# First version of a fused layernorm, cross-attention and quantised FFN kernel: five engine programs with hand-placed semaphores, a software-pipelined attention loop and reused SBUF regions

A Trainium2 kernel in raw Bass, reviewed for correctness before it was run.

## The reference

~~~python
import numpy as np
import jax
import jax.numpy as jnp
def _softmax(x, axis=-1):
    return jax.nn.softmax(x, axis=axis)
def _gelu(x):
    return jax.nn.gelu(x, approximate=True)
def _silu(x):
    return jax.nn.silu(x)
def _sigmoid(x):
    return jax.nn.sigmoid(x)
def _layernorm(x, axis=-1, eps=1e-05):
    m = jnp.mean(x, axis=axis, keepdims=True)
    v = jnp.var(x, axis=axis, keepdims=True)
    return (x - m) / jnp.sqrt(v + eps)
def _scatter_add(tgt, idx, src, axis=0):
    return tgt.at[idx].add(src)
def _segment_sum(src, seg, n):
    return jax.ops.segment_sum(src, seg, n)
kernel_name = 'mk_xattn_ffn_d1_seqx_r8_a7a450'
def setup_inputs(seed: int=0):
    np.random.seed(seed)
    _w = jnp.asarray
    def _rec_inputs():
        import jax
        import jax.numpy as jnp
        _rk = jax.random.key(seed)
        x = -0.0003929 + 0.9999 * jax.random.normal(jax.random.fold_in(_rk, 1), (16, 128, 256), jnp.float32)
        _lenS = 128 - jax.random.randint(jax.random.fold_in(_rk, 7), (16,), 0, max(1, 128 // 4) + 1, jnp.int32)
        _lenS2 = 128 - jax.random.randint(jax.random.fold_in(_rk, 8), (16,), 0, max(1, 128 // 4) + 1, jnp.int32)
        _ctx_1024P = jax.random.normal(jax.random.fold_in(_rk, 11), (16, 16, 128), jnp.float32)
        _ctx_1024c = jax.random.dirichlet(jax.random.fold_in(_rk, 511), 0.3 * jnp.ones((16,), jnp.float32), (16, 128))
        _ctx_1024t = jnp.einsum('bsk,bkd->bsd', _ctx_1024c, _ctx_1024P)
        _ctx_1024t = _ctx_1024t * jax.lax.rsqrt(jnp.mean(jnp.square(_ctx_1024t)) + 1e-12) * 0.953939
        ctx_1024 = 0.000227908 + 0.99994 * (_ctx_1024t + 0.3 * jax.random.normal(jax.random.fold_in(_rk, 611), (16, 128, 128), jnp.float32))
        return (x, ctx_1024)
    x, ctx_1024 = _rec_inputs()
    def _L0_xattn_setup():
        import jax, jax.numpy as jnp
        import numpy as np
        EPS = 1e-05
        def rmsnorm(x, g, eps=EPS):
            var = jnp.mean(jnp.square(x), axis=-1, keepdims=True)
            return x * jax.lax.rsqrt(var + eps) * g
        key = jax.random.key(seed)
        ks = jax.random.split(key, 8)
        B, Sq, Skv = (2, 512, 64)
        dim, cdim, H, D = (256, 128, 16, 128)
        inner = H * D
        s = lambda f: 1.0 / np.sqrt(f)
        return {'hidden_states': jax.random.normal(ks[0], (B, Sq, dim), jnp.float32), 'encoder_hidden_states': jax.random.normal(ks[1], (B, Skv, cdim), jnp.float32), 'Wq': jax.random.normal(ks[2], (dim, inner), jnp.float32) * s(dim), 'Wk': jax.random.normal(ks[3], (cdim, inner), jnp.float32) * s(cdim), 'Wv': jax.random.normal(ks[4], (cdim, inner), jnp.float32) * s(cdim), 'Wo': jax.random.normal(ks[5], (inner, dim), jnp.float32) * s(inner), 'gq': jnp.ones((D,), jnp.float32), 'gk': jnp.ones((D,), jnp.float32)}
    _L0_xattn_all = _L0_xattn_setup()
    _L0_xattn_in = {k: v for k, v in _L0_xattn_all.items() if k in ('Wq', 'Wk', 'Wv', 'Wo', 'gq', 'gk')}
    del _L0_xattn_all
    def _L0_ffn_setup():
        import jax, jax.numpy as jnp
        import numpy as np
        EPS = 1e-05
        RMS_EPS = 1e-06
        def activation_quant(x, num_bits=8):
            qn = -2 ** (num_bits - 1)
            qp = 2 ** (num_bits - 1) - 1
            xf = x.astype(jnp.float32)
            s = qp / jnp.clip(jnp.max(jnp.abs(xf), axis=-1, keepdims=True), EPS, None)
            return (jnp.clip(jnp.round(xf * s), qn, qp) / s).astype(x.dtype)
        def weight_quant(w):
            wf = w.astype(jnp.float32)
            s = 1.0 / jnp.clip(jnp.mean(jnp.abs(wf)), EPS, None)
            return (jnp.clip(jnp.round(wf * s), -1.0, 1.0) / s).astype(w.dtype)
        def bit_linear(x, w):
            qx = x + jax.lax.stop_gradient(activation_quant(x) - x)
            qw = w + jax.lax.stop_gradient(weight_quant(w) - w)
            return jnp.einsum('bsh,oh->bso', qx, qw)
        def rms_norm(x, weight, eps=RMS_EPS):
            xf = x.astype(jnp.float32)
            var = jnp.mean(xf * xf, axis=-1, keepdims=True)
            return weight * (xf * jax.lax.rsqrt(var + eps)).astype(x.dtype)
        key = jax.random.key(seed)
        k1, k2, k3, k4 = jax.random.split(key, 4)
        B, S, H, I = (2, 256, 256, 1024)
        scale = 1.0 / np.sqrt(H)
        return {'x': jax.random.normal(k1, (B, S, H), dtype=jnp.float32), 'w_gate': jax.random.normal(k2, (I, H), dtype=jnp.float32) * scale, 'w_up': jax.random.normal(k3, (I, H), dtype=jnp.float32) * scale, 'w_down': jax.random.normal(k4, (H, I), dtype=jnp.float32) * (1.0 / np.sqrt(I)), 'ln_weight': jnp.ones((I,), dtype=jnp.float32)}
    _L0_ffn_all = _L0_ffn_setup()
    _L0_ffn_in = {k: v for k, v in _L0_ffn_all.items() if k in ('w_gate', 'w_up', 'w_down', 'ln_weight')}
    del _L0_ffn_all
    return {'x': x, 'ctx_1024': ctx_1024, 'L0_xattn_Wq': _L0_xattn_in['Wq'], 'L0_xattn_Wk': _L0_xattn_in['Wk'], 'L0_xattn_Wv': _L0_xattn_in['Wv'], 'L0_xattn_Wo': _L0_xattn_in['Wo'], 'L0_xattn_gq': _L0_xattn_in['gq'], 'L0_xattn_gk': _L0_xattn_in['gk'], 'L0_ffn_w_gate': _L0_ffn_in['w_gate'], 'L0_ffn_w_up': _L0_ffn_in['w_up'], 'L0_ffn_w_down': _L0_ffn_in['w_down'], 'L0_ffn_ln_weight': _L0_ffn_in['ln_weight']}
def reference(x, ctx_1024, L0_xattn_Wq, L0_xattn_Wk, L0_xattn_Wv, L0_xattn_Wo, L0_xattn_gq, L0_xattn_gk, L0_ffn_w_gate, L0_ffn_w_up, L0_ffn_w_down, L0_ffn_ln_weight):
    import jax
    import jax.numpy as jnp
    def _L0_xattn_ref(hidden_states, encoder_hidden_states, Wq, Wk, Wv, Wo, gq, gk):
        import jax, jax.numpy as jnp
        import numpy as np
        EPS = 1e-05
        def rmsnorm(x, g, eps=EPS):
            var = jnp.mean(jnp.square(x), axis=-1, keepdims=True)
            return x * jax.lax.rsqrt(var + eps) * g
        B, Sq, _ = hidden_states.shape
        Skv = encoder_hidden_states.shape[1]
        D = gq.shape[0]
        H = Wq.shape[1] // D
        scale = 1.0 / np.sqrt(D)
        q = (hidden_states @ Wq).reshape(B, Sq, H, D)
        k = (encoder_hidden_states @ Wk).reshape(B, Skv, H, D)
        v = (encoder_hidden_states @ Wv).reshape(B, Skv, H, D)
        q = rmsnorm(q, gq)
        k = rmsnorm(k, gk)
        scores = jnp.einsum('bqhd,bkhd->bhqk', q, k) * scale
        attn = jax.nn.softmax(scores, axis=-1)
        out = jnp.einsum('bhqk,bkhd->bqhd', attn, v)
        out = out.reshape(B, Sq, H * D)
        return out @ Wo
    def _L0_ffn_ref(x, w_gate, w_up, w_down, ln_weight):
        import jax, jax.numpy as jnp
        import numpy as np
        EPS = 1e-05
        RMS_EPS = 1e-06
        def activation_quant(x, num_bits=8):
            qn = -2 ** (num_bits - 1)
            qp = 2 ** (num_bits - 1) - 1
            xf = x.astype(jnp.float32)
            s = qp / jnp.clip(jnp.max(jnp.abs(xf), axis=-1, keepdims=True), EPS, None)
            return (jnp.clip(jnp.round(xf * s), qn, qp) / s).astype(x.dtype)
        def weight_quant(w):
            wf = w.astype(jnp.float32)
            s = 1.0 / jnp.clip(jnp.mean(jnp.abs(wf)), EPS, None)
            return (jnp.clip(jnp.round(wf * s), -1.0, 1.0) / s).astype(w.dtype)
        def bit_linear(x, w):
            qx = x + jax.lax.stop_gradient(activation_quant(x) - x)
            qw = w + jax.lax.stop_gradient(weight_quant(w) - w)
            return jnp.einsum('bsh,oh->bso', qx, qw)
        def rms_norm(x, weight, eps=RMS_EPS):
            xf = x.astype(jnp.float32)
            var = jnp.mean(xf * xf, axis=-1, keepdims=True)
            return weight * (xf * jax.lax.rsqrt(var + eps)).astype(x.dtype)
        h = jax.nn.silu(bit_linear(x, w_gate)) * bit_linear(x, w_up)
        h = rms_norm(h, ln_weight)
        return bit_linear(h, w_down)
    x = x + _L0_xattn_ref(_layernorm(x, axis=-1), ctx_1024, L0_xattn_Wq, L0_xattn_Wk, L0_xattn_Wv, L0_xattn_Wo, L0_xattn_gq, L0_xattn_gk)
    x = x + _L0_ffn_ref(_layernorm(x, axis=-1), L0_ffn_w_gate, L0_ffn_w_up, L0_ffn_w_down, L0_ffn_ln_weight)
    return x
_drawn_inputs = setup_inputs
def setup_inputs(seed=0):
    import zlib
    import numpy as np
    out = dict(_drawn_inputs(seed))
    spreads = {'L0_xattn_gq': (1.0, 0.2), 'L0_xattn_gk': (1.0, 0.2), 'L0_ffn_ln_weight': (1.0, 0.2)}
    factors = {}
    for name, (base, spread) in spreads.items():
        noise = np.random.default_rng([zlib.crc32(name.encode()), seed]).standard_normal(out[name].shape)
        drawn = base * np.exp(spread * noise) if base else spread * noise
        out[name] = jnp.asarray(drawn.astype(out[name].dtype))
    for name, factor in factors.items():
        out[name] = (out[name] * factor).astype(out[name].dtype)
    return out
~~~

## The kernel

A first version; none has passed the check yet.

The kernel computes the whole block, layernorm, cross-attention with RMS-normed q and k, residual, layernorm, BitNet-style FFN and residual, with activations resident in SBUF. Attention operands are split into high and low fp16 parts, so that three fp16 matmuls stand in for one fp32 matmul, and Wv·Wo is folded per head into `As`. Attention runs as a software pipeline over 64 (batch, head-group) items, with each stage at a fixed lag. The FFN rounds weights and activations with the 1.5·2^23 constant and reuses the attention buffers.

~~~python
from contextlib import ExitStack
import concourse.bass as bass
from concourse import mybir
from concourse.alu_op_type import AluOpType as ALU
F32 = mybir.dt.float32
F16 = mybir.dt.float16
ACT = mybir.ActivationFunctionType
AX_X = mybir.AxisListType.X
ABSMAX = bass.bass_isa.ReduceOp.absmax
RADD = bass.bass_isa.ReduceOp.add
P = 128
B, SQ, DM = 16, 128, 256
SKV, CD = 128, 128
H, D = 16, 128
INNER = H * D
FF = 1024
KT = DM // P
G, HG = 4, 4
GW = HG * D
NT = B * G
FJ = FF // P
ATT_EPS = 1e-5
LN_EPS = 1e-5
Q_EPS = 1e-5
RMS_EPS = 1e-6
TINY = 1e-15
ROUND = 12582912.0
TOP = 4096.0
H_SCALE = 256.0
Q_SHIFT = 2.0 ** -13
SQ_SHIFT = 2.0 ** -21
K_SCALE = 256.0
P_SCALE = 32768.0
O_SHIFT = 2.0 ** -12
AT_SSQ, AT_TK, AT_S, AT_TP, AT_O, AT_E = 1, 2, 3, 5, 6, 7
LAST = AT_E
def build_program(nc, x, ctx, ctxT, wq, wk, wvT, wo, gq, gk, wgT, wuT, wdT, lnw, out):
    stack = ExitStack()
    with stack:
        def sb(name, shape, dt=F32):
            return stack.enter_context(nc.sbuf_tensor(name, shape, dt))
        def pb(name, shape, dt=F32):
            return stack.enter_context(nc.psum_tensor(name, shape, dt))
        def sem(name):
            return stack.enter_context(nc.semaphore(name))
        xs = sb("xs", [P, B, DM])
        hT = sb("hT", [P, 2, KT, B * SQ], F16)
        wqs = sb("wqs", [P, 2, KT, INNER], F16)
        wks = sb("wks", [P, 2, INNER], F16)
        cTs = sb("cTs", [P, 2, B * SKV], F16)
        cs = sb("cs", [P, 2, B, CD], F16)
        As = sb("As", [P, 2, H, DM], F16)
        stage = sb("stage", [P, 6144])
        wq_f = stage[:, 0:KT * INNER].rearrange("p (k n) -> p k n", k=KT)
        wk_f = stage[:, KT * INNER:6144]
        A_f = stage[:, 0:H * DM].rearrange("p (h n) -> p h n", h=H)
        cT_f = sb("cT_f", [P, B * SKV])
        c_f = sb("c_f", [P, B, CD])
        wvo = sb("wvo", [P, 6144])
        wvT_f = wvo[:, 0:H * CD].rearrange("p (h c) -> p h c", h=H)
        wo_f = wvo[:, H * CD:6144].rearrange("p (h n) -> p h n", h=H)
        ident = sb("ident", [P, P], F16)
        ones = sb("ones", [P, 2], F16)
        gqk = sb("gqk", [P, 2])
        st6 = sb("st6", [P, B, 6])
        mv = sb("mv", [P, B, 2])
        hf = sb("hf", [P, 2, DM])
        hs = sb("hs", [P, 2, 2, DM], F16)
        rstd = sb("rstd", [P, B])
        negh = sb("negh", [P, 16])
        amax = sb("amax", [P, 4])
        gmax = sb("gmax", [P, 4])
        scl = sb("scl", [P, 4])
        amaxA = sb("amaxA", [P, 1])
        gmaxA = sb("gmaxA", [P, 1])
        sclA = sb("sclA", [P, 1])
        gg = sb("gg", [P, 1])
        gcol = sb("gcol", [P, 1])
        epsq = sb("epsq", [P, 1])
        epsk = sb("epsk", [P, 1])
        mulq = sb("mulq", [P, 1])
        osc = sb("osc", [P, 1])
        tmp = sb("tmp", [P, 8])
        ksq = wvo[:, 0 * 2 * GW:1 * 2 * GW].rearrange("p (s n) -> p s n", s=2)
        kss = sb("kss", [P, 2, HG])
        kse = sb("kse", [P, 2, HG])
        rk = sb("rk", [P, 2, HG])
        kn = wvo[:, 1 * 2 * GW:2 * 2 * GW].rearrange("p (s n) -> p s n", s=2)
        khl = sb("khl", [P, 2, 2, GW], F16)
        kT = sb("kT", [P, 2, 2, GW], F16)
        qhl = sb("qhl", [P, 4, 2, GW], F16)
        qsq = wvo[:, 2 * 2 * GW:3 * 2 * GW].rearrange("p (s n) -> p s n", s=2)
        qshl = sb("qshl", [P, 2, 2, GW], F16)
        qse = sb("qse", [P, 2, HG])
        rq = sb("rq", [P, 4, HG])
        smax = sb("smax", [P, 2, HG])
        nbias = sb("nbias", [P, 2, HG])
        pe = wvo[:, 3 * 2 * GW:4 * 2 * GW].rearrange("p (s n) -> p s n", s=2)
        psm = sb("psm", [P, 2, HG])
        rinv = sb("rinv", [P, 2, HG])
        pn = wvo[:, 4 * 2 * GW:5 * 2 * GW].rearrange("p (s n) -> p s n", s=2)
        phl = sb("phl", [P, 2, 2, GW], F16)
        pT = sb("pT", [P, 2, 2, GW], F16)
        ohl = sb("ohl", [P, 2, 2, GW], F16)
        KB = pb("KB", [P, GW])
        QB = pb("QB", [P, GW])
        SB = pb("SB", [P, GW])
        OB = pb("OB", [P, GW])
        TK = pb("TK", [P, 2 * GW], F16)
        TP = pb("TP", [P, 2 * GW], F16)
        EB = pb("EB", [P, 512])
        MB = pb("MB", [P, 512])
        x_in = sem("x_in")
        wq_in = sem("wq_in")
        wk_in = sem("wk_in")
        cT_in = sem("cT_in")
        c_in = sem("c_in")
        wvo_in = sem("wvo_in")
        g_in = sem("g_in")
        ffn_in = sem("ffn_in")
        consts = sem("consts")
        chain = sem("chain")
        pchain = sem("pchain")
        stats = sem("stats")
        rstd_ok = sem("rstd_ok")
        amax_ok = sem("amax_ok")
        gmax_ok = sem("gmax_ok")
        scales_ok = sem("scales_ok")
        h_ok = sem("h_ok")
        hhi_ok = sem("hhi_ok")
        hlo_ok = sem("hlo_ok")
        hT_ps = sem("hT_ps")
        hT_ok = sem("hT_ok")
        w_hi = sem("w_hi")
        w_lo = sem("w_lo")
        A_ps = sem("A_ps")
        A_cp = sem("A_cp")
        Amax_ok = sem("Amax_ok")
        AgM_ok = sem("AgM_ok")
        Ascl_ok = sem("Ascl_ok")
        A_hi = sem("A_hi")
        A_lo = sem("A_lo")
        k_ps = sem("k_ps")
        ksq_ok = sem("ksq_ok")
        kred = sem("kred")
        kss_ok = sem("kss_ok")
        rk_ok = sem("rk_ok")
        kn_ok = sem("kn_ok")
        khi_ok = sem("khi_ok")
        klo_ok = sem("klo_ok")
        kT_ps = sem("kT_ps")
        kT_ok = sem("kT_ok")
        q_ps = sem("q_ps")
        qhi_ok = sem("qhi_ok")
        qlo_ok = sem("qlo_ok")
        qsq_ok = sem("qsq_ok")
        qslo_ok = sem("qslo_ok")
        ssq_ps = sem("ssq_ps")
        qse_ok = sem("qse_ok")
        rq_ok = sem("rq_ok")
        s_ps = sem("s_ps")
        smax_ok = sem("smax_ok")
        nb_ok = sem("nb_ok")
        exp_ok = sem("exp_ok")
        rinv_ok = sem("rinv_ok")
        pn_ok = sem("pn_ok")
        phi_ok = sem("phi_ok")
        plo_ok = sem("plo_ok")
        pT_ps = sem("pT_ps")
        pT_ok = sem("pT_ok")
        o_ps = sem("o_ps")
        ohi_ok = sem("ohi_ok")
        olo_ok = sem("olo_ok")
        e_ps = sem("e_ps")
        x1_ok = sem("x1_ok")
        absum = sb("absum", [P, 3])
        gsum = sb("gsum", [P, 3])
        wmean = sb("wmean", [P, 3])
        winv = sb("winv", [P, 3])
        roundc = sb("roundc", [P, 1])
        wgq = cTs[:, :, :].rearrange("p a (k n) -> p (a k) n", k=2)[:, 0:2, :]
        wuq = cTs[:, :, :].rearrange("p a (k n) -> p (a k) n", k=2)[:, 2:4, :]
        wdq = wks[:, 0, :].rearrange("p (j n) -> p j n", j=FJ)
        wr = wqs[:, :, :, :].rearrange("p a k n -> p (a k n)").bitcast(F32)
        lnr = hT[:, 0, 0, :].bitcast(F32)
        fx = sb("fx", [P, 2, DM])
        fxr = sb("fxr", [P, 2, DM])
        fxq = sb("fxq", [P, 2, DM], F16)
        fxT = sb("fxT", [P, 2, KT, P], F16)
        fmv = sb("fmv", [P, 2, 2])
        fs6 = sb("fs6", [P, 2, 6])
        frs = sb("frs", [P, 2, 1])
        fam = sb("fam", [P, 2, 1])
        fsc = sb("fsc", [P, 2, 8])
        frr = sb("frr", [P, 2, 1])
        buf = wvo
        sil = buf[:, 0:1024]
        junk = buf[:, 1024:2048]
        hh = buf[:, 2048:4096].rearrange("p (s n) -> p s n", s=2)
        hw = buf[:, 4096:6144].rearrange("p (s n) -> p s n", s=2)
        hr = stage[:, 0:2048].rearrange("p (s n) -> p s n", s=2)
        hq = stage[:, 2048:3072].bitcast(F16).rearrange("p (s n) -> p s n", s=2)
        hqT = stage[:, 3072:4096].bitcast(F16).rearrange("p (s j n) -> p s j n", s=2, j=FJ)
        fo = stage[:, 4096:4608].rearrange("p (s n) -> p s n", s=2)
        GB = [KB, QB]
        UB = [SB, OB]
        wsum_ok = sem("wsum_ok")
        wgs_ok = sem("wgs_ok")
        wscl_ok = sem("wscl_ok")
        wr_ok = sem("wr_ok")
        wc_ok = sem("wc_ok")
        lnr_in = sem("lnr_in")
        att_done = sem("att_done")
        f_mv = sem("f_mv")
        f_rs = sem("f_rs")
        f_sx = sem("f_sx")
        f_xr = sem("f_xr")
        f_xq = sem("f_xq")
        f_xT_ps = sem("f_xT_ps")
        f_xT = sem("f_xT")
        f_gu = sem("f_gu")
        f_sil = sem("f_sil")
        f_hh = sem("f_hh")
        f_ssq = sem("f_ssq")
        f_hw = sem("f_hw")
        f_am = sem("f_am")
        f_rr = sem("f_rr")
        f_s2 = sem("f_s2")
        f_hr = sem("f_hr")
        f_hq = sem("f_hq")
        f_hT_ps = sem("f_hT_ps")
        f_hT = sem("f_hT")
        f_y = sem("f_y")
        f_out = sem("f_out")
        stored = sem("stored")
        block = stack.enter_context(nc.Block())
        def steps(eng, step):
            for b in (0, 1):
                for g in range(G):
                    step(b, g)
            with eng.Fori(2, B) as b:
                for g in range(G):
                    step(b, g)
            for s in range(NT, NT + LAST + 1):
                step(s // G, s % G)
        def live(b, g, off):
            return not isinstance(b, int) or 0 <= G * b + g - off < NT
        def batch(b, g, off):
            return b + (g - off) // G
        def need(eng, s, b, g, off, back=0):
            k = g - off + 1 - back
            if isinstance(b, int):
                if G * b + k > 0:
                    eng.wait_ge(s, G * b + k)
            else:
                eng.wait_ge(s, b * G + k)
        def pairs(matmul, out, left, right, start, stop):
            for n, (i, j) in enumerate(((0, 0), (0, 1), (1, 0))):
                last = matmul(out, lhsT=left(i), rhs=right(j), start=start and n == 0, stop=stop and n == 2)
            return last
        def heads(ap):
            return ap.rearrange("p (h n) -> p h n", h=HG)
        def spread(ap, n):
            return ap.rearrange("p (h a) -> p h a", a=1).to_broadcast([P, HG, n])
        @block.sync
        def _(sp):
            for i in range(4):
                sp.dma_start(xs[:, 4 * i:4 * i + 4, :],
                             x[4 * i:4 * i + 4].rearrange("b p n -> p b n")).then_inc(x_in, 16)
            sp.dma_start(cT_f[:, :], ctxT).then_inc(cT_in, 16)
            sp.dma_start(wk_f, wk).then_inc(wk_in, 16)
            sp.dma_start(c_f[:, :, :], ctx.rearrange("b p n -> p b n")).then_inc(c_in, 16)
            sp.wait_ge(A_hi, 1)
            sp.wait_ge(A_lo, 1)
            sp.dma_start(stage[:, 0:2048].rearrange("p (k n) -> p k n", k=KT),
                         wgT.rearrange("(k p) n -> p k n", p=P)).then_inc(ffn_in, 16)
            sp.dma_start(stage[:, 2048:4096].rearrange("p (k n) -> p k n", k=KT),
                         wuT.rearrange("(k p) n -> p k n", p=P)).then_inc(ffn_in, 16)
            sp.dma_start(stage[:, 4096:6144].rearrange("p (j n) -> p j n", j=FJ),
                         wdT.rearrange("(j p) n -> p j n", p=P)).then_inc(ffn_in, 16)
            sp.wait_ge(q_ps, NT)
            sp.dma_start(lnr, lnw.to_broadcast([P, FF])).then_inc(lnr_in, 16)
            for t in range(B):
                sp.wait_ge(f_out, t + 1)
                sp.dma_start(out[t], fo[:, t % 2, :]).then_inc(stored, 16)
            sp.wait_ge(stored, 16 * B)
        @block.gpsimd
        def _(pool):
            pool.memset(ident[:, :], 0.0).then_inc(pchain, 1)
            pool.memset(negh[:, :], -0.5).then_inc(consts, 1)
            pool.memset(ones[:, :], 1.0).then_inc(consts, 1)
            pool.memset(roundc[:, :], ROUND).then_inc(consts, 1)
            pool.wait_ge(pchain, 1)
            pool.affine_select(out=ident[:, :], in_=ident[:, :], compare_op=ALU.not_equal, fill=1.0,
                               base=0, pattern=[[-1, P]], channel_multiplier=1).then_inc(consts, 1)
            pool.wait_ge(consts, 4)
            pool.wait_ge(stats, 1)
            pool.tensor_tensor(rstd[:, :], rstd[:, :], negh[:, 0:B], ALU.pow).then_inc(rstd_ok, 1)
            pool.wait_ge(amax_ok, 1)
            pool.partition_all_reduce(gmax[:, :], amax[:, :], P, ABSMAX).then_inc(gmax_ok, 1)
            pool.wait_ge(Amax_ok, 1)
            pool.partition_all_reduce(gmaxA[:, :], amaxA[:, :], P, ABSMAX).then_inc(AgM_ok, 1)
            def step(b, g):
                if live(b, g, 2):
                    s = (g - 2) % 2
                    need(pool, khi_ok, b, g, 2)
                    pool.tensor_tensor(khl[:, s, 1, :], kn[:, s, :], khl[:, s, 0, :],
                                       ALU.subtract).then_inc(klo_ok, 1)
                if live(b, g, 1):
                    s = (g - 1) % 2
                    need(pool, qsq_ok, b, g, 1)
                    need(pool, ssq_ps, b, g, 1, 2)
                    pool.tensor_tensor(qshl[:, s, 1, :], qsq[:, s, :], qshl[:, s, 0, :],
                                       ALU.subtract).then_inc(qslo_ok, 1)
                    need(pool, kss_ok, b, g, 1)
                    need(pool, kn_ok, b, g, 1, 2)
                    pool.tensor_tensor(rk[:, s, :], kse[:, s, :], negh[:, 0:HG],
                                       ALU.pow).then_inc(rk_ok, 1)
                if live(b, g, 4):
                    s = (g - 4) % 2
                    need(pool, phi_ok, b, g, 4)
                    need(pool, pT_ps, b, g, 4, 2)
                    pool.tensor_tensor(phl[:, s, 1, :], pn[:, s, :], phl[:, s, 0, :],
                                       ALU.subtract).then_inc(plo_ok, 1)
                if live(b, g, 1):
                    s = (g - 1) % 2
                    need(pool, qse_ok, b, g, 1)
                    need(pool, exp_ok, b, g, 1, 4)
                    pool.tensor_tensor(rq[:, (g - 1) % 4, :], qse[:, s, :], negh[:, 0:HG],
                                       ALU.pow).then_inc(rq_ok, 1)
            steps(pool, step)
            pool.wait_ge(wsum_ok, 1)
            pool.partition_all_reduce(gsum[:, :], absum[:, :], P, RADD).then_inc(wgs_ok, 1)
            pool.wait_ge(lnr_in, 16)
            def root_in(t):
                pool.wait_ge(f_mv, t + 1)
                pool.tensor_tensor(frs[:, t % 2, :], fsc[:, t % 2, 0:1], negh[:, 0:1],
                                   ALU.pow).then_inc(f_rs, 1)
            root_in(0)
            for t in range(B):
                if t + 1 < B:
                    root_in(t + 1)
                pool.wait_ge(f_hh, t + 1)
                if t >= 2:
                    pool.wait_ge(f_hr, t - 1)
                pool.tensor_tensor(hw[:, t % 2, :], hh[:, t % 2, :], lnr, ALU.mult).then_inc(f_hw, 1)
                pool.wait_ge(f_ssq, 2 * t + 2)
                pool.tensor_tensor(frr[:, t % 2, :], fsc[:, t % 2, 1:2], negh[:, 0:1],
                                   ALU.pow).then_inc(f_rr, 1)
        @block.scalar
        def _(act):
            act.dma_start(wq_f, wq.rearrange("(k p) n -> p k n", p=P)).then_inc(wq_in, 16)
            act.dma_start(gqk[:, 0:1], gq).then_inc(g_in, 16)
            act.dma_start(gqk[:, 1:2], gk).then_inc(g_in, 16)
            act.dma_start(wvT_f, wvT.rearrange("(h d) c -> d h c", d=D)).then_inc(wvo_in, 16)
            act.dma_start(wo_f, wo.rearrange("(h d) n -> d h n", d=D)).then_inc(wvo_in, 16)
            def copy_scaled(o, i, s):
                return act.activation(o, i, ACT.Copy, scale=s)
            def h_high(b):
                act.wait_ge(h_ok, b + 1)
                if b >= 2:
                    act.wait_ge(hT_ps, b - 1)
                act.copy(hs[:, b % 2, 0, :], hf[:, b % 2, :]).then_inc(hhi_ok, 1)
            def h_out(b):
                act.wait_ge(hT_ps, b + 1)
                bank = (TK, TP)[b % 2]
                act.copy(hT[:, :, :, b * SQ:(b + 1) * SQ],
                         bank[:, 0:512].rearrange("p (a k n) -> p a k n", a=2, k=KT)).then_inc(hT_ok, 1)
            for b in range(B):
                h_high(b)
                if b >= 1:
                    h_out(b - 1)
            h_out(B - 1)
            act.wait_ge(scales_ok, 1)
            copy_scaled(wks[:, 0, :], wk_f, scl[:, 2:3]).then_inc(w_hi, 1)
            copy_scaled(cTs[:, 0, :], cT_f[:, :], scl[:, 1:2]).then_inc(w_hi, 1)
            copy_scaled(wqs[:, 0, :, :], wq_f, scl[:, 0:1]).then_inc(w_hi, 1)
            copy_scaled(cs[:, 0, :, :], c_f[:, :, :], scl[:, 1:2]).then_inc(w_hi, 1)
            act.wait_ge(w_lo, 4)
            for i in range(H // 2):
                act.wait_ge(A_ps, i + 1)
                bank = (KB, QB, SB, OB)[i % 4]
                act.copy(A_f[:, 2 * i:2 * i + 2, :],
                         bank[:, :].rearrange("p (h n) -> p h n", h=2)).then_inc(A_cp, 1)
            act.wait_ge(Ascl_ok, 1)
            copy_scaled(As[:, 0, :, :], A_f, sclA[:, 0:1]).then_inc(A_hi, 1)
            def step(b, g):
                if live(b, g, AT_O):
                    s = (g - AT_O) % 2
                    need(act, o_ps, b, g, AT_O)
                    need(act, e_ps, b, g, AT_O, 2)
                    act.activation(ohl[:, s, 0, :], OB[:, :], ACT.Copy, scale=O_SHIFT).then_inc(ohi_ok, 1)
                if live(b, g, AT_S):
                    s = (g - AT_S) % 2
                    need(act, nb_ok, b, g, AT_S)
                    need(act, pn_ok, b, g, AT_S, 2)
                    for h in range(HG):
                        ins = act.activation(pe[:, s, h * SKV:(h + 1) * SKV], SB[:, h * SKV:(h + 1) * SKV],
                                             ACT.Exp, scale=rq[:, (g - AT_S) % 4, h:h + 1],
                                             bias=nbias[:, s, h:h + 1], accum_out=psm[:, s, h:h + 1])
                    ins.then_inc(exp_ok, 1)
                if live(b, g, AT_TK):
                    s = (g - AT_TK) % 2
                    need(act, kT_ps, b, g, AT_TK)
                    need(act, s_ps, b, g, AT_TK, 2)
                    act.copy(kT[:, s, :, :], TK[:, :].rearrange("p (a n) -> p a n", a=2)).then_inc(kT_ok, 1)
                if live(b, g, 1):
                    s = (g - 1) % 2
                    need(act, kn_ok, b, g, 1)
                    need(act, kT_ps, b, g, 1, 2)
                    act.copy(khl[:, s, 0, :], kn[:, s, :]).then_inc(khi_ok, 1)
                if live(b, g, 0):
                    s = g % 2
                    need(act, k_ps, b, g, 0)
                    need(act, kss_ok, b, g, 0, 2)
                    act.activation(ksq[:, s, :], KB[:, :], ACT.Square).then_inc(ksq_ok, 1)
                    need(act, q_ps, b, g, 0)
                    need(act, s_ps, b, g, 0, 4)
                    copy_scaled(qhl[:, g, 0, :], QB[:, :], gcol[:, 0:1]).then_inc(qhi_ok, 1)
                    need(act, qslo_ok, b, g, 0, 2)
                    act.activation(qsq[:, s, :], QB[:, :], ACT.Square, scale=SQ_SHIFT)
                    need(act, ssq_ps, b, g, 0, 2)
                    act.activation(qshl[:, s, 0, :], QB[:, :], ACT.Square, scale=SQ_SHIFT).then_inc(qsq_ok, 1)
            steps(act, step)
            act.wait_ge(wscl_ok, 1)
            act.wait_ge(q_ps, NT)
            for i in range(3):
                if i >= 2:
                    act.wait_ge(wc_ok, i - 1)
                act.activation(wr[:, (i % 2) * 2048:(i % 2 + 1) * 2048], stage[:, i * 2048:(i + 1) * 2048],
                               ACT.Identity, scale=winv[:, i:i + 1], bias=roundc[:, 0:1]).then_inc(wr_ok, 1)
            def x_round(t):
                act.wait_ge(f_sx, t + 1)
                if t >= 2:
                    act.wait_ge(f_xq, t - 1)
                act.activation(fxr[:, t % 2, :], fx[:, t % 2, :], ACT.Identity,
                               scale=fsc[:, t % 2, 2:3], bias=roundc[:, 0:1]).then_inc(f_xr, 1)
            x_round(0)
            for t in range(B):
                s = t % 2
                act.wait_ge(f_gu, t + 1)
                if t >= 1:
                    act.wait_ge(f_hh, t)
                for i in range(2):
                    act.activation(sil[:, i * 512:(i + 1) * 512], GB[i][:, :], ACT.Silu,
                                   scale=fsc[:, s, 3:4]).then_inc(f_sil, 1)
                if t + 1 < B:
                    x_round(t + 1)
                act.wait_ge(f_hh, t + 1)
                if t >= 1:
                    act.wait_ge(f_ssq, 2 * t)
                act.activation(junk, hh[:, s, :], ACT.Square, accum_out=fam[:, s, :]).then_inc(f_ssq, 1)
                act.wait_ge(f_s2, t + 1)
                if t >= 2:
                    act.wait_ge(f_hq, t - 1)
                act.activation(hr[:, s, :], hw[:, s, :], ACT.Identity, scale=fsc[:, s, 6:7],
                               bias=roundc[:, 0:1]).then_inc(f_hr, 1)
                act.wait_ge(f_hT_ps, t + 1)
                if t >= 2:
                    act.wait_ge(f_y, t - 1)
                act.copy(hqT[:, s, :, :], TP[:, :].rearrange("p (j n) -> p j n", j=FJ)).then_inc(f_hT, 1)
        @block.vector
        def _(dve):
            count = [0]
            def link(ins):
                count[0] += 1
                ins.then_inc(chain, 1)
                dve.wait_ge(chain, count[0])
            for i in range(4):
                dve.wait_ge(x_in, 16 * i + 16)
                for b in range(4 * i, 4 * i + 4):
                    ins = dve.bn_stats(st6[:, b, :], xs[:, b, :])
            link(ins)
            for b in range(B):
                ins = dve.bn_aggr(mv[:, b, :], st6[:, b, :])
            link(ins)
            dve.tensor_scalar(rstd[:, :], mv[:, :, 1], LN_EPS, None, ALU.add).then_inc(stats, 1)
            dve.wait_ge(cT_in, 16)
            dve.tensor_reduce(amax[:, 1:2], cT_f[:, :], axis=AX_X, op=ALU.max, apply_absolute_value=True)
            dve.wait_ge(g_in, 32)
            link(dve.tensor_tensor(gg[:, :], gqk[:, 0:1], gqk[:, 1:2], ALU.mult))
            dve.tensor_reduce(amax[:, 3:4], gg[:, :], axis=AX_X, op=ALU.max, apply_absolute_value=True)
            dve.wait_ge(wk_in, 16)
            dve.tensor_reduce(amax[:, 2:3], wk_f, axis=AX_X, op=ALU.max, apply_absolute_value=True)
            dve.wait_ge(wq_in, 16)
            dve.tensor_reduce(amax[:, 0:1], stage[:, 0:KT * INNER], axis=AX_X, op=ALU.max,
                              apply_absolute_value=True).then_inc(amax_ok, 1)
            dve.wait_ge(rstd_ok, 1)
            link(dve.tensor_scalar(rstd[:, :], rstd[:, :], H_SCALE, None, ALU.mult))
            def h_low(b):
                dve.wait_ge(hhi_ok, b + 1)
                dve.tensor_tensor(hs[:, b % 2, 1, :], hf[:, b % 2, :], hs[:, b % 2, 0, :],
                                  ALU.subtract).then_inc(hlo_ok, 1)
            for b in range(B):
                if b >= 2:
                    h_low(b - 2)
                    dve.wait_ge(hlo_ok, b - 1)
                dve.tensor_scalar(hf[:, b % 2, :], xs[:, b, :], mv[:, b, 0:1], rstd[:, b:b + 1],
                                  ALU.subtract, ALU.mult).then_inc(h_ok, 1)
            h_low(B - 2)
            h_low(B - 1)
            dve.wait_ge(gmax_ok, 1)
            link(dve.tensor_scalar(tmp[:, 0:4], gmax[:, :], TINY, None, ALU.max))
            link(dve.reciprocal(tmp[:, 4:8], tmp[:, 0:4]))
            link(dve.tensor_scalar(scl[:, :], tmp[:, 4:8], TOP, None, ALU.mult))
            dve.tensor_scalar(gcol[:, :], gg[:, :], tmp[:, 7:8], Q_SHIFT, ALU.mult, ALU.mult)
            link(dve.tensor_scalar(epsq[:, :], scl[:, 0:1], scl[:, 0:1], Q_EPS * 2.0 ** -19, ALU.mult, ALU.mult))
            link(dve.tensor_scalar(mulq[:, :], tmp[:, 7:8], tmp[:, 7:8], 2.0 ** 32, ALU.mult, ALU.mult))
            link(dve.tensor_scalar(epsk[:, :], scl[:, 1:2], scl[:, 2:3], None, ALU.mult))
            link(dve.tensor_scalar(epsk[:, :], epsk[:, :], epsk[:, :], D * Q_EPS, ALU.mult, ALU.mult))
            dve.tensor_scalar(amax[:, 0:1], tmp[:, 4:5], 1.0, None, ALU.mult).then_inc(scales_ok, 1)
            def low(o, i, s, hi, n):
                dve.wait_ge(w_hi, n)
                dve.scalar_tensor_tensor(out=o, in0=i, scalar=s, in1=hi, op0=ALU.mult,
                                         op1=ALU.subtract).then_inc(w_lo, 1)
            low(wks[:, 1, :], wk_f, scl[:, 2:3], wks[:, 0, :], 1)
            low(cTs[:, 1, :], cT_f[:, :], scl[:, 1:2], cTs[:, 0, :], 2)
            low(wqs[:, 1, :, :], wq_f, scl[:, 0:1], wqs[:, 0, :, :], 3)
            dve.wait_ge(c_in, 16)
            low(cs[:, 1, :, :], c_f[:, :, :], scl[:, 1:2], cs[:, 0, :, :], 4)
            dve.wait_ge(A_cp, H // 2)
            dve.tensor_reduce(amaxA[:, :], stage[:, 0:H * DM], axis=AX_X, op=ALU.max,
                              apply_absolute_value=True).then_inc(Amax_ok, 1)
            dve.wait_ge(AgM_ok, 1)
            link(dve.tensor_scalar(gmaxA[:, :], gmaxA[:, :], TINY, None, ALU.max))
            link(dve.reciprocal(sclA[:, :], gmaxA[:, :]))
            link(dve.tensor_scalar(sclA[:, :], sclA[:, :], TOP, None, ALU.mult))
            link(dve.tensor_scalar(osc[:, :], scl[:, 1:2], sclA[:, :], P_SCALE * O_SHIFT, ALU.mult, ALU.mult))
            dve.reciprocal(osc[:, :], osc[:, :]).then_inc(Ascl_ok, 1)
            dve.wait_ge(A_hi, 1)
            dve.scalar_tensor_tensor(out=As[:, 1, :, :], in0=A_f, scalar=sclA[:, 0:1], in1=As[:, 0, :, :],
                                     op0=ALU.mult, op1=ALU.subtract).then_inc(A_lo, 1)
            def step(b, g):
                if live(b, g, 1):
                    s, r = (g - 1) % 2, (g - 1) % 4
                    need(dve, qhi_ok, b, g, 1)
                    dve.scalar_tensor_tensor(out=qhl[:, r, 1, :], in0=QB[:, :], scalar=gcol[:, 0:1],
                                             in1=qhl[:, r, 0, :], op0=ALU.mult,
                                             op1=ALU.subtract).then_inc(qlo_ok, 1)
                    need(dve, ksq_ok, b, g, 1)
                    need(dve, rk_ok, b, g, 1, 2)
                    dve.tensor_reduce(kss[:, s, :], heads(ksq[:, s, :]), axis=AX_X,
                                      op=ALU.add).then_inc(kred, 1)
                    need(dve, kred, b, g, 1)
                    dve.tensor_scalar(kse[:, s, :], kss[:, s, :], epsk[:, 0:1], 2.0 ** -23,
                                      ALU.add, ALU.mult).then_inc(kss_ok, 1)
                if live(b, g, AT_O):
                    s = (g - AT_O) % 2
                    need(dve, ohi_ok, b, g, AT_O)
                    dve.scalar_tensor_tensor(out=ohl[:, s, 1, :], in0=OB[:, :], scalar=O_SHIFT,
                                             in1=ohl[:, s, 0, :], op0=ALU.mult,
                                             op1=ALU.subtract).then_inc(olo_ok, 1)
                if live(b, g, AT_TP):
                    s = (g - AT_TP) % 2
                    need(dve, pT_ps, b, g, AT_TP)
                    need(dve, o_ps, b, g, AT_TP, 2)
                    dve.tensor_copy(pT[:, s, :, :], TP[:, :].rearrange("p (a n) -> p a n", a=2)).then_inc(pT_ok, 1)
                if live(b, g, AT_S):
                    s, r = (g - AT_S) % 2, (g - AT_S) % 4
                    need(dve, s_ps, b, g, AT_S)
                    dve.tensor_reduce(smax[:, s, :], heads(SB[:, :]), axis=AX_X, op=ALU.max).then_inc(smax_ok, 1)
                    need(dve, smax_ok, b, g, AT_S)
                    need(dve, rq_ok, b, g, AT_S)
                    need(dve, exp_ok, b, g, AT_S, 2)
                    dve.scalar_tensor_tensor(out=nbias[:, s, :], in0=smax[:, s, :], scalar=-1.0,
                                             in1=rq[:, r, :], op0=ALU.mult, op1=ALU.mult).then_inc(nb_ok, 1)
                if live(b, g, 1):
                    s = (g - 1) % 2
                    need(dve, rk_ok, b, g, 1)
                    need(dve, klo_ok, b, g, 1, 2)
                    dve.tensor_tensor(heads(kn[:, s, :]), heads(KB[:, :]), spread(rk[:, s, :], D),
                                      ALU.mult).then_inc(kn_ok, 1)
                    need(dve, ssq_ps, b, g, 1)
                    need(dve, rq_ok, b, g, 1, 2)
                    dve.tensor_scalar(qse[:, s, :], MB[:, 0:HG], epsq[:, 0:1], mulq[:, 0:1],
                                      ALU.add, ALU.mult).then_inc(qse_ok, 1)
                if live(b, g, AT_S):
                    s = (g - AT_S) % 2
                    need(dve, exp_ok, b, g, AT_S)
                    dve.reciprocal(rinv[:, s, :], psm[:, s, :]).then_inc(rinv_ok, 1)
                    need(dve, rinv_ok, b, g, AT_S)
                    need(dve, plo_ok, b, g, AT_S, 2)
                    dve.scalar_tensor_tensor(out=heads(pn[:, s, :]), in0=heads(pe[:, s, :]), scalar=P_SCALE,
                                             in1=spread(rinv[:, s, :], SKV), op0=ALU.mult,
                                             op1=ALU.mult).then_inc(pn_ok, 1)
                    need(dve, pn_ok, b, g, AT_S)
                    need(dve, pT_ps, b, g, AT_S, 2)
                    dve.tensor_copy(phl[:, s, 0, :], pn[:, s, :]).then_inc(phi_ok, 1)
                if (g - AT_E) % G == G - 1 and live(b, g, AT_E):
                    bb = batch(b, g, AT_E)
                    need(dve, e_ps, b, g, AT_E)
                    dve.scalar_tensor_tensor(out=xs[:, bb, :], in0=EB[:, 0:DM], scalar=osc[:, 0:1],
                                             in1=xs[:, bb, :], op0=ALU.mult, op1=ALU.add).then_inc(x1_ok, 1)
            steps(dve, step)
            dve.wait_ge(ffn_in, 48)
            for i in range(3):
                ins = dve.tensor_reduce(absum[:, i:i + 1], stage[:, i * 2048:(i + 1) * 2048], axis=AX_X,
                                        op=ALU.add, apply_absolute_value=True)
            ins.then_inc(wsum_ok, 1)
            dve.wait_ge(wgs_ok, 1)
            link(dve.tensor_scalar(wmean[:, :], gsum[:, :], 1.0 / (DM * FF), 1e-5, ALU.mult, ALU.max))
            dve.reciprocal(winv[:, :], wmean[:, :]).then_inc(wscl_ok, 1)
            dve.wait_ge(k_ps, NT)
            for i, dst in enumerate((wgq, wuq, wdq)):
                dve.wait_ge(wr_ok, i + 1)
                v = wr[:, (i % 2) * 2048:(i % 2 + 1) * 2048]
                link(dve.tensor_scalar(v, v, -ROUND, -1.0, ALU.add, ALU.max))
                n = dst.shape[1]
                dve.tensor_scalar(dst, v.rearrange("p (k n) -> p k n", k=n), 1.0, None,
                                  ALU.min).then_inc(wc_ok, 1)
            def var_in(t):
                s = t % 2
                link(dve.bn_stats(fs6[:, s, :], xs[:, t, :]))
                link(dve.bn_aggr(fmv[:, s, :], fs6[:, s, :]))
                dve.tensor_scalar(fsc[:, s, 0:1], fmv[:, s, 1:2], LN_EPS, None, ALU.add).then_inc(f_mv, 1)
            def x_scale(t):
                s = t % 2
                dve.wait_ge(f_rs, t + 1)
                link(dve.tensor_scalar(fx[:, s, :], xs[:, t, :], fmv[:, s, 0:1], frs[:, s, :],
                                       ALU.subtract, ALU.mult))
                link(dve.tensor_reduce(fsc[:, s, 7:8], fx[:, s, :], axis=AX_X, op=ALU.max,
                                       apply_absolute_value=True))
                link(dve.tensor_scalar(fsc[:, s, 7:8], fsc[:, s, 7:8], 1e-5, 1.0 / 127, ALU.max, ALU.mult))
                dve.tensor_scalar(fsc[:, s, 3:5], wmean[:, 0:2], fsc[:, s, 7:8], None, ALU.mult)
                dve.reciprocal(fsc[:, s, 2:3], fsc[:, s, 7:8]).then_inc(f_sx, 1)
            def x_quant(t):
                s = t % 2
                dve.wait_ge(f_xr, t + 1)
                if t >= 2:
                    dve.wait_ge(f_xT_ps, t - 1)
                dve.tensor_scalar(fxq[:, s, :], fxr[:, s, :], -ROUND, None, ALU.add).then_inc(f_xq, 1)
                dve.wait_ge(f_xT_ps, t + 1)
                if t >= 2:
                    dve.wait_ge(f_gu, t - 1)
                dve.tensor_copy(fxT[:, s, :, :], TK[:, 0:2 * P].rearrange("p (k n) -> p k n", k=KT)).then_inc(f_xT, 1)
            def finish(t):
                s = t % 2
                dve.wait_ge(f_y, t + 1)
                if t >= 2:
                    dve.wait_ge(stored, 16 * (t - 1))
                dve.scalar_tensor_tensor(out=fo[:, s, :], in0=EB[:, 0:DM], scalar=fsc[:, s, 5:6],
                                         in1=xs[:, t, :], op0=ALU.mult, op1=ALU.add).then_inc(f_out, 1)
            var_in(0)
            dve.wait_ge(wc_ok, 3)
            x_scale(0)
            x_quant(0)
            for t in range(B):
                s = t % 2
                for i in range(2):
                    dve.wait_ge(f_sil, 2 * t + i + 1)
                    if i == 0 and t >= 2:
                        dve.wait_ge(f_ssq, 2 * t - 2)
                        dve.wait_ge(f_hw, t - 1)
                    ins = dve.scalar_tensor_tensor(out=hh[:, s, i * 512:(i + 1) * 512], in0=UB[i][:, :],
                                                   scalar=fsc[:, s, 4:5], in1=sil[:, i * 512:(i + 1) * 512],
                                                   op0=ALU.mult, op1=ALU.mult)
                ins.then_inc(f_hh, 1)
                if t >= 1:
                    finish(t - 1)
                if t + 1 < B:
                    var_in(t + 1)
                    x_scale(t + 1)
                    x_quant(t + 1)
                dve.wait_ge(f_ssq, 2 * t + 1)
                dve.tensor_scalar(fsc[:, s, 1:2], fam[:, s, :], 1.0 / FF, RMS_EPS, ALU.mult,
                                  ALU.add).then_inc(f_ssq, 1)
                dve.wait_ge(f_hw, t + 1)
                link(dve.tensor_reduce(fsc[:, s, 7:8], hw[:, s, :], axis=AX_X, op=ALU.max,
                                       apply_absolute_value=True))
                dve.wait_ge(f_rr, t + 1)
                link(dve.tensor_scalar(fsc[:, s, 7:8], fsc[:, s, 7:8], frr[:, s, :], 1e-5, ALU.mult, ALU.max))
                link(dve.tensor_scalar(fsc[:, s, 7:8], fsc[:, s, 7:8], 1.0 / 127, None, ALU.mult))
                link(dve.reciprocal(fsc[:, s, 6:7], fsc[:, s, 7:8]))
                dve.tensor_scalar(fsc[:, s, 5:6], fsc[:, s, 7:8], wmean[:, 2:3], None, ALU.mult)
                dve.tensor_scalar(fsc[:, s, 6:7], fsc[:, s, 6:7], frr[:, s, :], None, ALU.mult).then_inc(f_s2, 1)
                dve.wait_ge(f_hr, t + 1)
                if t >= 2:
                    dve.wait_ge(f_hT_ps, t - 1)
                dve.tensor_scalar(hq[:, s, :], hr[:, s, :], -ROUND, None, ALU.add).then_inc(f_hq, 1)
            finish(B - 1)
        @block.tensor
        def _(te):
            te.wait_ge(consts, 4)
            for b in range(B):
                te.wait_ge(hlo_ok, b + 1)
                if b >= 2:
                    te.wait_ge(hT_ok, b - 1)
                bank = (TK, TP)[b % 2]
                for a in range(2):
                    for k in range(KT):
                        c = (a * KT + k) * P
                        ins = te.transpose(bank[:, c:c + P], hs[:, b % 2, a, k * P:(k + 1) * P], ident[:, :])
                ins.then_inc(hT_ps, 1)
            te.wait_ge(wvo_in, 32)
            for i in range(H // 2):
                if i >= 4:
                    te.wait_ge(A_cp, i - 3)
                bank = (KB, QB, SB, OB)[i % 4]
                for j in range(2):
                    ins = te.matmul(bank[:, j * DM:(j + 1) * DM], lhsT=wvT_f[:, 2 * i + j, :],
                                    rhs=wo_f[:, 2 * i + j, :], start=True, stop=True)
                ins.then_inc(A_ps, 1)
            te.wait_ge(hT_ok, B)
            te.wait_ge(w_lo, 4)
            te.wait_ge(A_cp, H // 2)
            def step(b, g):
                if live(b, g, AT_E):
                    gi, s = (g - AT_E) % G, (g - AT_E) % 2
                    if gi == 0 and not (isinstance(b, int) and G * b + g - AT_E == 0):
                        te.wait_ge(x1_ok, batch(b, g, AT_E))
                    if isinstance(b, int) and G * b + g == AT_E:
                        te.wait_ge(A_lo, 1)
                        te.wait_ge(A_hi, 1)
                    need(te, olo_ok, b, g, AT_E)
                    for h in range(HG):
                        ins = pairs(te.matmul, EB[:, 0:DM],
                                    lambda i: ohl[:, s, i, h * SQ:(h + 1) * SQ],
                                    lambda j: As[:, j, gi * HG + h, :],
                                    gi == 0 and h == 0, gi == G - 1 and h == HG - 1)
                    ins.then_inc(e_ps, 1)
                if live(b, g, AT_O):
                    s, bb = (g - AT_O) % 2, batch(b, g, AT_O)
                    need(te, pT_ok, b, g, AT_O)
                    need(te, olo_ok, b, g, AT_O, 1)
                    pairs(te.matmul, OB[:, :], lambda i: cs[:, i, bb, :], lambda j: pT[:, s, j, :],
                          True, True).then_inc(o_ps, 1)
                if live(b, g, AT_TP):
                    s = (g - AT_TP) % 2
                    need(te, plo_ok, b, g, AT_TP)
                    need(te, pT_ok, b, g, AT_TP, 1)
                    for a in range(2):
                        for h in range(HG):
                            c = a * GW + h * P
                            ins = te.transpose(TP[:, c:c + P], phl[:, s, a, h * P:(h + 1) * P], ident[:, :])
                    ins.then_inc(pT_ps, 1)
                if live(b, g, AT_S):
                    s, r = (g - AT_S) % 2, (g - AT_S) % 4
                    need(te, kT_ok, b, g, AT_S)
                    need(te, qlo_ok, b, g, AT_S)
                    need(te, exp_ok, b, g, AT_S, 1)
                    for h in range(HG):
                        c = slice(h * P, (h + 1) * P)
                        ins = pairs(te.matmul, SB[:, c], lambda i: qhl[:, r, i, c],
                                    lambda j: kT[:, s, j, c], True, True)
                    ins.then_inc(s_ps, 1)
                if live(b, g, AT_TK):
                    s = (g - AT_TK) % 2
                    need(te, klo_ok, b, g, AT_TK)
                    need(te, kT_ok, b, g, AT_TK, 1)
                    for a in range(2):
                        for h in range(HG):
                            c = a * GW + h * P
                            ins = te.transpose(TK[:, c:c + P], khl[:, s, a, h * P:(h + 1) * P], ident[:, :])
                    ins.then_inc(kT_ps, 1)
                if live(b, g, AT_SSQ):
                    s = (g - AT_SSQ) % 2
                    need(te, qslo_ok, b, g, AT_SSQ)
                    need(te, qse_ok, b, g, AT_SSQ, 1)
                    for h in range(HG):
                        for a in range(2):
                            ins = te.matmul(MB[:, h:h + 1], lhsT=qshl[:, s, a, h * P:(h + 1) * P],
                                            rhs=ones[:, 0:1], start=a == 0, stop=a == 1)
                    ins.then_inc(ssq_ps, 1)
                if live(b, g, 0):
                    need(te, kn_ok, b, g, 0, 1)
                    tok = bass.ds(b * SKV, SKV)
                    pairs(te.matmul, KB[:, :], lambda i: cTs[:, i, tok],
                          lambda j: wks[:, j, g * GW:(g + 1) * GW], True, True).then_inc(k_ps, 1)
                    need(te, qlo_ok, b, g, 0, 1)
                    need(te, qsq_ok, b, g, 0, 1)
                    for h in range(HG):
                        c = slice((g * HG + h) * D, (g * HG + h + 1) * D)
                        for k in range(KT):
                            ins = pairs(te.matmul, QB[:, h * SQ:(h + 1) * SQ], lambda i: wqs[:, i, k, c],
                                        lambda j: hT[:, j, k, tok], k == 0, k == KT - 1)
                    ins.then_inc(q_ps, 1)
            steps(te, step)
            te.wait_ge(wc_ok, 3)
            def x_transpose(t):
                te.wait_ge(f_xq, t + 1)
                if t >= 1:
                    te.wait_ge(f_xT, t)
                for k in range(KT):
                    ins = te.transpose(TK[:, k * P:(k + 1) * P], fxq[:, t % 2, k * P:(k + 1) * P], ident[:, :])
                ins.then_inc(f_xT_ps, 1)
            def gate_up(t):
                te.wait_ge(f_xT, t + 1)
                if t >= 1:
                    te.wait_ge(f_hh, t)
                for banks, w in ((GB, wgq), (UB, wuq)):
                    for i in range(2):
                        for k in range(KT):
                            ins = te.matmul(banks[i][:, :], lhsT=fxT[:, t % 2, k, :],
                                            rhs=w[:, k, i * 512:(i + 1) * 512], start=k == 0, stop=k == KT - 1)
                ins.then_inc(f_gu, 1)
            def down(t):
                s = t % 2
                te.wait_ge(f_hq, t + 1)
                if t >= 1:
                    te.wait_ge(f_hT, t)
                for j in range(FJ):
                    ins = te.transpose(TP[:, j * P:(j + 1) * P], hq[:, s, j * P:(j + 1) * P], ident[:, :])
                ins.then_inc(f_hT_ps, 1)
                te.wait_ge(f_hT, t + 1)
                if t >= 1:
                    te.wait_ge(f_out, t)
                for j in range(FJ):
                    ins = te.matmul(EB[:, 0:DM], lhsT=hqT[:, s, j, :], rhs=wdq[:, j, :],
                                    start=j == 0, stop=j == FJ - 1)
                ins.then_inc(f_y, 1)
            x_transpose(0)
            gate_up(0)
            for t in range(B):
                if t + 1 < B:
                    x_transpose(t + 1)
                    gate_up(t + 1)
                down(t)
_OUT = (B, SQ, DM)
def kernel(x, ctx_1024, L0_xattn_Wq, L0_xattn_Wk, L0_xattn_Wv, L0_xattn_Wo, L0_xattn_gq, L0_xattn_gk,
           L0_ffn_w_gate, L0_ffn_w_up, L0_ffn_w_down, L0_ffn_ln_weight):
    import numpy as np
    import concourse.bacc as bacc
    from concourse.bass_utils import run_bass_kernel_spmd
    nc = bacc.Bacc("TRN2", target_bir_lowering=False, num_devices=1)
    ctx = np.asarray(ctx_1024)
    arrays = {
        "x": np.asarray(x),
        "ctx": ctx,
        "ctxT": ctx.transpose(2, 0, 1).reshape(CD, B * SKV),
        "wq": np.asarray(L0_xattn_Wq),
        "wk": np.asarray(L0_xattn_Wk),
        "wvT": np.asarray(L0_xattn_Wv).T,
        "wo": np.asarray(L0_xattn_Wo),
        "gq": np.asarray(L0_xattn_gq).reshape(D, 1),
        "gk": np.asarray(L0_xattn_gk).reshape(D, 1),
        "wgT": np.asarray(L0_ffn_w_gate).T,
        "wuT": np.asarray(L0_ffn_w_up).T,
        "wdT": np.asarray(L0_ffn_w_down).T,
        "lnw": np.asarray(L0_ffn_ln_weight).reshape(1, FF),
    }
    arrays = {f"in_{k}": np.ascontiguousarray(v) for k, v in arrays.items()}
    args = [nc.dram_tensor(k, v.shape, mybir.dt.from_np(v.dtype), kind="ExternalInput").ap()
            for k, v in arrays.items()]
    args.append(nc.dram_tensor("out_0", _OUT, F32, kind="ExternalOutput").ap())
    build_program(nc, *args)
    r = run_bass_kernel_spmd(nc, [arrays], core_ids=[0])
    return r.results[0]["out_0"]
~~~

## The check

The check is the build for the chip, then a run in the instruction-level simulator with its race detector on. The run must end, and the outputs must be finite and agree with the reference within bounds. The ways it can end:

A. it passes
B. a data race: two accesses to the same memory (SBUF, PSUM or DRAM) that nothing orders, a PSUM bank conflict among them
C. a semaphore race: a wait that different increments can meet, or an increment or clear that is not ordered with a wait and can change what the wait sees
D. deadlock or hang: instructions wait on each other for ever, whether the build finds the cycle, the simulator stops, or the run times out
E. NaN or inf turns up in an output or on the way
F. wrong values: finite, but they differ from the reference by more than the check allows
G. a read of memory that was never written or still holds another tile's data, or an access out of bounds
H. the build refuses the kernel: no space, an operand or instruction that the hardware rules do not allow, or a check of the builder such as low-precision accumulation
I. the chip stops the program with an error

## The review, before the run

**Input DMAs against first readers (highest risk).**
- `wq_f`, `wk_f`, `cT_f` and `gqk`: DVE waits `wq_in`, `wk_in`, `cT_in` and `g_in` before `amax_ok`. ACT inherits that order through `gmax_ok` and `scales_ok`. Safe.
- `wvT_f` and `wo_f`: `te.wait_ge(wvo_in, 32)` is the total of two DMAs. Safe.
- `c_f`: SP writes it with `sp.dma_start(c_f[:, :, :], ...).then_inc(c_in, 16)`. The only wait on `c_in` in the program is DVE's, just before `low(cs[:, 1, :, :], ...)`.
- ACT reads `c_f` earlier, in `copy_scaled(cs[:, 0, :, :], c_f[:, :, :], scl[:, 1:2])`, having waited only on `scales_ok` since the h loop.
- DVE posts `scales_ok` before it waits on `c_in`, so no chain orders the DMA write before ACT's read. `low(..., 4)` waits for ACT through `w_hi`, which is the other direction.
- The c load is queued behind the `wk` load. Even with FIFO completion, `wk_in` says nothing about c. In practice the data has probably landed, so values could be right, but the write and the read are unordered. This place deserves the least trust.

**Shared DMA semaphores.**
- `x_in` takes four DMAs in flight, and DVE waits at 16, 32, 48 and 64.
- `stored` is waited at `16 * (t - 1)` while store t-1 may also be in flight.
- The Trainium skill, "DMA: Bandwidth & Descriptors", says a later DMA's increments can fill an earlier count. This is a second, weaker candidate, depending on whether the detector treats one queue as ordered.

**PSUM banks.**
- Eight tensors of 2 KiB fill the eight banks.
- After `qhi_ok`, DVE's `qhl[:, r, 1, :]` reads `QB` while ACT's two `Square` passes read it too. These are unordered reads of one bank. The Trainium skill, "PSUM — Partial Sum Buffer", counts read against read as a collision. Whether the simulator reports it is uncertain.
- `KB`, `SB`, `OB`, `TK`, `TP`, `MB` and `EB` are read in sequence, and each is freed by a back-1 wait or `x1_ok`.

**Attention pipeline counts.**
- Item i = 4b+g-off, and `need` waits for i+1-back.
- Two-slot buffers use back 2. `qhl` and `rq` have four slots and use back 4. Each checked slot has its last reader covered, directly or through a chain.
- Within a step, K(t) needs kn(t-1), then rk(t-1), then kss(t-1), all of which can run before it. TK(t-2) needs klo(t-2), which needs khi(t-2) from step t-1. There is no cycle.
- The dynamic loop covers t = 8..63. The tail runs 64..71, which drains lag 7.

**FFN.**
- `wr` over `wqs` and `lnr` over `hT` wait `q_ps` 64. `wgq`, `wuq` and `wdq` wait `k_ps` 64. Stage reloads wait `A_hi` and `A_lo`. Safe.
- `f_ssq` is raised by ACT and then DVE, but each waits for the other, so the order is total.
- `hh`, `hw`, `hr`, `hq`, `hqT`, `fxq`, `fxT` and `fo` each have a reuse wait at t-2.
- The first trips of te, ACT, DVE and Pool were traced without a cycle.
- DVE's read-after-write steps go through `link` or a round trip.

**Shapes and numerics.**
- SBUF is about 200,000 bytes per partition against about 212,800 usable. About 92 semaphores are used.
- K scale: 2^11.5/√128 = 256. Score exponent: -13+8+5 = 0, leaving 1/√128. `epsq`: 2^7·2^16·2^-42 = 2^-19. `pn` and `ohl` stay at or below 32768, inside fp16.
- The rounding trick gives exact integers in fp16. Only near-tie flips differ from the reference.

**Chances.** A 4%, B 75%, C 11%, D 1%, E 1%, F 3%, G 2%, H 2%, I 1%.

Forecast: B

## The result

The version failed with a semaphore race.

~~~text
SemaphoreRace: DVE (I-1091) waits for semaphore $100 x_in >= 16, which can be met by SP (I-52) (incremented it to 16) and also by SP (I-55) (incremented it to 64): on hardware the wait may pass after either.
~~~

## The repair

A later version passed the same check. Against the failing version:

~~~diff
--- before.py
+++ after.py
@@ -110,7 +110,7 @@
         TP = pb("TP", [P, 2 * GW], F16)
         EB = pb("EB", [P, 512])
         MB = pb("MB", [P, 512])
-        x_in = sem("x_in")
+        x_in = [sem(f"x_in{i}") for i in range(4)]
         wq_in = sem("wq_in")
         wk_in = sem("wk_in")
         cT_in = sem("cT_in")
@@ -232,7 +232,7 @@
         f_hT = sem("f_hT")
         f_y = sem("f_y")
         f_out = sem("f_out")
-        stored = sem("stored")
+        stored = [sem(f"stored{i}") for i in range(2)]
         block = stack.enter_context(nc.Block())
         def steps(eng, step):
             for b in (0, 1):
@@ -266,7 +266,7 @@
         def _(sp):
             for i in range(4):
                 sp.dma_start(xs[:, 4 * i:4 * i + 4, :],
-                             x[4 * i:4 * i + 4].rearrange("b p n -> p b n")).then_inc(x_in, 16)
+                             x[4 * i:4 * i + 4].rearrange("b p n -> p b n")).then_inc(x_in[i], 16)
             sp.dma_start(cT_f[:, :], ctxT).then_inc(cT_in, 16)
             sp.dma_start(wk_f, wk).then_inc(wk_in, 16)
             sp.dma_start(c_f[:, :, :], ctx.rearrange("b p n -> p b n")).then_inc(c_in, 16)
@@ -282,8 +282,9 @@
             sp.dma_start(lnr, lnw.to_broadcast([P, FF])).then_inc(lnr_in, 16)
             for t in range(B):
                 sp.wait_ge(f_out, t + 1)
-                sp.dma_start(out[t], fo[:, t % 2, :]).then_inc(stored, 16)
-            sp.wait_ge(stored, 16 * B)
+                sp.dma_start(out[t], fo[:, t % 2, :]).then_inc(stored[t % 2], 16)
+            for i in range(2):
+                sp.wait_ge(stored[i], 16 * B // 2)
         @block.gpsimd
         def _(pool):
             pool.memset(ident[:, :], 0.0).then_inc(pchain, 1)
@@ -375,6 +376,7 @@
             copy_scaled(wks[:, 0, :], wk_f, scl[:, 2:3]).then_inc(w_hi, 1)
             copy_scaled(cTs[:, 0, :], cT_f[:, :], scl[:, 1:2]).then_inc(w_hi, 1)
             copy_scaled(wqs[:, 0, :, :], wq_f, scl[:, 0:1]).then_inc(w_hi, 1)
+            act.wait_ge(c_in, 16)
             copy_scaled(cs[:, 0, :, :], c_f[:, :, :], scl[:, 1:2]).then_inc(w_hi, 1)
             act.wait_ge(w_lo, 4)
             for i in range(H // 2):
@@ -467,7 +469,7 @@
                 ins.then_inc(chain, 1)
                 dve.wait_ge(chain, count[0])
             for i in range(4):
-                dve.wait_ge(x_in, 16 * i + 16)
+                dve.wait_ge(x_in[i], 16)
                 for b in range(4 * i, 4 * i + 4):
                     ins = dve.bn_stats(st6[:, b, :], xs[:, b, :])
             link(ins)
@@ -533,7 +535,7 @@
             def step(b, g):
                 if live(b, g, 1):
                     s, r = (g - 1) % 2, (g - 1) % 4
-                    need(dve, qhi_ok, b, g, 1)
+                    need(dve, qsq_ok, b, g, 1)
                     dve.scalar_tensor_tensor(out=qhl[:, r, 1, :], in0=QB[:, :], scalar=gcol[:, 0:1],
                                              in1=qhl[:, r, 0, :], op0=ALU.mult,
                                              op1=ALU.subtract).then_inc(qlo_ok, 1)
@@ -637,7 +639,7 @@
                 s = t % 2
                 dve.wait_ge(f_y, t + 1)
                 if t >= 2:
-                    dve.wait_ge(stored, 16 * (t - 1))
+                    dve.wait_ge(stored[s], 16 * (t // 2))
                 dve.scalar_tensor_tensor(out=fo[:, s, :], in0=EB[:, 0:DM], scalar=fsc[:, s, 5:6],
                                          in1=xs[:, t, :], op0=ALU.mult, op1=ALU.add).then_inc(f_out, 1)
             var_in(0)
~~~

## Which parts matter

Each of these was run through the same check:

- only the part of the repair at lines 378 to 378 (from `copy_scaled(cs[:, 0, :, :], c_f[:, :, :], scl[:, 1:2]).then_inc(w_hi, `) of the failing version: failed with a semaphore race, as before
- the repair without its part at lines 378 to 378 (from `copy_scaled(cs[:, 0, :, :], c_f[:, :, :], scl[:, 1:2]).then_inc(w_hi, `) of the failing version: failed with a data race ("RaceCondition: Single-core race (core 0) / READ(c_f) without proper synchronization with prior op WRITE(c_f) that updates c_in to 16, but this READ only waited on c_in >= 0. The prior op is SDMA packets on HWDGE queue of SP (qSPDynamicHW) engines 0,1,2,3,4,5,6,7,8,9,10,11,12,13,14,15 (#6 on engine 0). / Prior Instruction I-58 :  SP DMACopy out=[dt.float32@c_f_set:[[2048, 128], [128, 16], [1, 128]]] in=[dt.float32@in_ctx_set:[[512, 32], [16384, 16], [1, 512]]] queue=qSPDynamicHW mode=Copy oob_is_err=True cce_op=AluOpType.bypass single_packet=False dst_dge")

## Why

**The fault.** SP issues four loads of `x` back to back, with no wait between them. All four raise one semaphore:

`sp.dma_start(xs[:, 4 * i:4 * i + 4, :], ...).then_inc(x_in, 16)`

DVE consumes them in pieces with `dve.wait_ge(x_in, 16 * i + 16)`, that is at 16, 32, 48 and 64. After each wait it runs `bn_stats` on the four batches of that piece.

The author's count holds only if the loads complete in issue order. Nothing in the code imposes that order. All four loads can be in flight when DVE first waits, so an increment from a later load can help to meet the threshold 16.

The message says exactly this. The wait `x_in >= 16` is the `i = 0` trip, the only one whose threshold is 16. SP (I-52) raises the semaphore to 16 and SP (I-55) raises it to 64, which fits the first and last of the four loads. The wait therefore does not show that `xs[:, 0:4, :]` has landed. The waits at 32 and 48 have the same flaw. The wait at 64 is the full total, so only the whole set of increments meets it.

Waiting for a total is also why `wvo_in` at 32, `g_in` at 32 and `ffn_in` at 48 are sound, although each takes several DMAs.

**The repair of this fault.** `x_in = [sem(f"x_in{i}") for i in range(4)]`, with `.then_inc(x_in[i], 16)` and `dve.wait_ge(x_in[i], 16)`, gives each load its own semaphore. Each wait then has a single source. This is a cure: DVE now waits for the load whose bytes it reads.

**The same pattern at the stores.** `finish(t)` waits `stored >= 16 * (t - 1)` before it overwrites the `fo` slot of store t-2. `finish(t - 1)` has already raised `f_out`, so SP may have issued store t-1 too. At t = 2, store 1 could help to meet the 16 meant for store 0.

The repair gives one semaphore per slot, `stored[t % 2]`, and waits for `16 * (t // 2)`. Store t is issued only after `finish(t)`, so at most one store is in flight on that semaphore when the wait runs. The final waits are 16 * 16 // 2 = 128 on each, for eight stores each. No run isolates these lines, and the message names only `x_in`.

**A second, independent fault.** ACT read `c_f` in `copy_scaled(cs[:, 0, :, :], c_f[:, :, :], scl[:, 1:2])` without ever waiting on `c_in`. The runs separate it from the reported fault:
- With only `act.wait_ge(c_in, 16)` added, the check still failed with a semaphore race, as before. That line does not touch the reported fault.
- With everything else and without that line, the check failed with a data race, where the read of `c_f` "only waited on c_in >= 0". The line is needed for a pass.

**What stays open.** The change from `qhi_ok` to `qsq_ok` before DVE's read of `QB` puts that read after ACT's `Square` reads of the same bank. It plays no part in the `x_in` message, and no run shows whether the check needs it. Nor is it shown whether the `x_in` lines and the `c_in` line alone would pass (not run).

## On a chip

Yes, it could do harm on a chip: the Trainium skill's "DMA: Bandwidth & Descriptors" says that engines of a later DMA can fill an earlier DMA's count on a shared semaphore, and it reports stale partitions on trn2 from this. By the code, `bn_stats` could then take statistics of `x` rows that have not landed, while later reads of `xs` come after the wait at 64 and are covered; no chip run of this kernel is shown.

## The review in hindsight

The review found the faulty semaphore and described the mechanism, but chose another letter. It called the shared DMA semaphores "a second, weaker candidate, depending on whether the detector treats one queue as ordered", and gave C 11%.

The step that went wrong is that ranking. It left one-queue ordering open as a possible excuse, although the page it cited already says that a later DMA's increments can fill an earlier count. The code shows the rest: four `dma_start` calls with no wait between them, and a first wait at 16 of 64.

Program order pointed the same way. The `x_in` waits open DVE's program. ACT's read of `c_f` stands behind `scales_ok`, which DVE raises only after all four `x_in` waits.

The `c_f` finding was right as a fault. The run without its line failed with exactly that data race, so the forecast named a real second failure and not the first. The concern over `stored` matches what the repair changed. The concern over reads of `QB` was also met by the repair, though no run isolates it.

## What to carry to other kernels

When several DMAs raise one semaphore and can be in flight together, a wait for less than their full total does not show that any particular one has landed, because a later DMA's increments can help to meet it. Unless the wait is for their full total, give each in-flight load or buffer slot its own semaphore, for output stores as well as input loads. Check separately that every engine reading a loaded buffer has a chain back to that load's semaphore, because a wait by another engine further on does not cover it. When two such faults are found, the one reached later may be reported only after the first is repaired.
